# Layer 3 slot path: the order of the last per-tile subtraction on the Scalar engine, the place of the over-range vote on the Tensor engine, and the Vector engine's setup

A Trainium2 kernel in raw Bass, reviewed for correctness before it was run.

## The reference

~~~python
import numpy as np
import jax
import jax.numpy as jnp
def _softmax(x, axis=-1):
    return jax.nn.softmax(x, axis=axis)
def _gelu(x):
    return jax.nn.gelu(x, approximate=True)
def _silu(x):
    return jax.nn.silu(x)
def _sigmoid(x):
    return jax.nn.sigmoid(x)
def _layernorm(x, axis=-1, eps=1e-05):
    m = jnp.mean(x, axis=axis, keepdims=True)
    v = jnp.var(x, axis=axis, keepdims=True)
    return (x - m) / jnp.sqrt(v + eps)
def _scatter_add(tgt, idx, src, axis=0):
    return tgt.at[idx].add(src)
def _segment_sum(src, seg, n):
    return jax.ops.segment_sum(src, seg, n)
kernel_name = 'mk_adj_preln_d4_adj_r2_5a9217'
def setup_inputs(seed: int=0):
    np.random.seed(seed)
    _w = jnp.asarray
    def _rec_inputs():
        import jax
        import jax.numpy as jnp
        _gk = jax.random.key(seed)
        x = 0.0002141 + 1 * jax.random.normal(jax.random.fold_in(_gk, 1), (2048, 128), jnp.float32)
        _a = jax.random.bernoulli(jax.random.fold_in(_gk, 2), 0.000976562, (2048, 2048))
        _af = _a.astype(jnp.float32)
        adj = _af
        return (x, adj)
    x, adj = _rec_inputs()
    def _L0_gnn_setup():
        import jax, jax.numpy as jnp
        import numpy as np
        N = 3072
        IN_F = 128
        OUT_F = 128
        H = 4
        OUT_PER_HEAD = OUT_F // H
        ALPHA = 0.2
        NEG_BIG = -9000000000000000.0
        key = jax.random.key(seed)
        k1, k2, k3, k4 = jax.random.split(key, 4)
        h_mat = jax.random.normal(k1, (N, IN_F), dtype=jnp.float32)
        adj = (jax.random.uniform(k2, (N, N)) < 0.05).astype(jnp.float32)
        weight = jax.random.normal(k3, (IN_F, H * OUT_PER_HEAD), dtype=jnp.float32) * (1.0 / np.sqrt(IN_F))
        att_weight = jax.random.normal(k4, (H, 2 * OUT_PER_HEAD), dtype=jnp.float32) * (1.0 / np.sqrt(OUT_PER_HEAD))
        return {'h_mat': h_mat, 'adj': adj, 'weight': weight, 'att_weight': att_weight}
    _L0_gnn_all = _L0_gnn_setup()
    _L0_gnn_in = {k: v for k, v in _L0_gnn_all.items() if k in ('weight', 'att_weight')}
    del _L0_gnn_all
    def _L1_gnn_setup():
        import jax, jax.numpy as jnp
        import numpy as np
        N, E, D = (4096, 4096, 128)
        key = jax.random.key(seed)
        k1, k2 = jax.random.split(key)
        X = jax.random.normal(k1, (N, D), dtype=jnp.float32)
        H = jax.random.uniform(k2, (N, E), dtype=jnp.float32)
        return {'X': X, 'H': H}
    _L1_gnn_all = _L1_gnn_setup()
    _L1_gnn_in = {k: v for k, v in _L1_gnn_all.items() if k in ()}
    del _L1_gnn_all
    def _L2_gnn_setup():
        import jax, jax.numpy as jnp
        import numpy as np
        N, C_IN, C_OUT, K = (4096, 128, 128, 3)
        key = jax.random.key(seed)
        k1, k2, k3 = jax.random.split(key, 3)
        x = jax.random.normal(k1, (N, C_IN), dtype=jnp.float32)
        L = jax.random.normal(k2, (N, N), dtype=jnp.float32) / np.sqrt(N).astype(np.float32)
        W = jax.random.normal(k3, (K, C_OUT, C_IN), dtype=jnp.float32) / np.sqrt(C_IN).astype(np.float32)
        return {'x': x, 'L': L, 'W': W}
    _L2_gnn_all = _L2_gnn_setup()
    _L2_gnn_in = {k: v for k, v in _L2_gnn_all.items() if k in ('W',)}
    del _L2_gnn_all
    def _L3_gnn_setup():
        import jax, jax.numpy as jnp
        import numpy as np
        N_NODE = 2048
        N_FEA_IN = 128
        N_FEA_OUT = 128
        key = jax.random.key(seed)
        k_x, k_a, k_w, k_att = jax.random.split(key, 4)
        stdv_w = 1.0 / np.sqrt(N_FEA_OUT)
        stdv_a = 1.0 / np.sqrt(2 * N_FEA_OUT)
        X = jax.random.normal(k_x, (N_NODE, N_FEA_IN), dtype=jnp.float32)
        A = jax.random.uniform(k_a, (N_NODE, N_NODE), dtype=jnp.float32)
        W = jax.random.uniform(k_w, (N_FEA_IN, N_FEA_OUT), minval=-stdv_w, maxval=stdv_w, dtype=jnp.float32)
        a = jax.random.uniform(k_att, (1, 2 * N_FEA_OUT), minval=-stdv_a, maxval=stdv_a, dtype=jnp.float32)
        return {'X': X, 'A': A, 'W': W, 'a': a}
    _L3_gnn_all = _L3_gnn_setup()
    _L3_gnn_in = {k: v for k, v in _L3_gnn_all.items() if k in ('W', 'a')}
    del _L3_gnn_all
    return {'x': x, 'adj': adj, 'L0_gnn_weight': _L0_gnn_in['weight'], 'L0_gnn_att_weight': _L0_gnn_in['att_weight'], 'L2_gnn_W': _L2_gnn_in['W'], 'L3_gnn_W': _L3_gnn_in['W'], 'L3_gnn_a': _L3_gnn_in['a']}
def reference(x, adj, L0_gnn_weight, L0_gnn_att_weight, L2_gnn_W, L3_gnn_W, L3_gnn_a):
    import jax
    import jax.numpy as jnp
    def _L0_gnn_ref(h_mat, adj, weight, att_weight):
        import jax, jax.numpy as jnp
        import numpy as np
        N = 3072
        IN_F = 128
        OUT_F = 128
        H = 4
        OUT_PER_HEAD = OUT_F // H
        ALPHA = 0.2
        NEG_BIG = -9000000000000000.0
        n = h_mat.shape[0]
        wh = jnp.matmul(h_mat, weight).reshape(n, H, OUT_PER_HEAD)
        a_src = att_weight[:, :OUT_PER_HEAD]
        a_dst = att_weight[:, OUT_PER_HEAD:]
        logit_parent = jnp.einsum('nhf,hf->nh', wh, a_src)
        logit_child = jnp.einsum('nhf,hf->nh', wh, a_dst)
        e = jax.nn.leaky_relu(logit_parent[:, None, :] + logit_child[None, :, :], ALPHA)
        att = jnp.where(adj[..., None] > 0, e, NEG_BIG)
        att = jax.nn.softmax(att, axis=1)
        h_prime = jnp.einsum('njh,jhf->nhf', att, wh)
        return h_prime.reshape(n, -1)
    def _L1_gnn_ref(X, H):
        import jax, jax.numpy as jnp
        import numpy as np
        N, E, D = (4096, 4096, 128)
        msg = jnp.matmul(H.T, X)
        inv_deg = 1.0 / H.sum(axis=0)
        inv_deg = jnp.where(jnp.isinf(inv_deg), 0.0, inv_deg)
        return msg * inv_deg[:, None]
    def _L2_gnn_ref(x, L, W):
        import jax, jax.numpy as jnp
        import numpy as np
        N, C_IN, C_OUT, K = (4096, 128, 128, 3)
        k = W.shape[0]
        T0 = x
        T1 = L @ x
        out = T0 @ W[0].T
        if k > 1:
            out = out + T1 @ W[1].T
        for j in range(2, k):
            T2 = 2.0 * (L @ T1) - T0
            out = out + T2 @ W[j].T
            T0, T1 = (T1, T2)
        return out
    def _L3_gnn_ref(X, A, W, a):
        import jax, jax.numpy as jnp
        import numpy as np
        N_NODE = 2048
        N_FEA_IN = 128
        N_FEA_OUT = 128
        XW = jnp.matmul(X, W)
        f = W.shape[1]
        s_col = jnp.matmul(XW, a[0, :f])
        s_row = jnp.matmul(XW, a[0, f:])
        Z1 = jax.nn.leaky_relu(s_row[:, None] + s_col[None, :], negative_slope=0.01)
        den = jnp.exp(Z1)
        num = jnp.matmul(A, den)
        att = jnp.where(num != 0, den / jnp.where(num != 0, num, 1.0), 0.0)
        H = jnp.matmul(A, jnp.matmul(att, XW))
        return H
    h = jnp.maximum(_layernorm(x, axis=-1), 0.0)
    x = x + _L0_gnn_ref(h, adj, L0_gnn_weight, L0_gnn_att_weight)
    h = jnp.maximum(_layernorm(x, axis=-1), 0.0)
    x = x + _L1_gnn_ref(h, adj)
    h = jnp.maximum(_layernorm(x, axis=-1), 0.0)
    x = x + _L2_gnn_ref(h, adj, L2_gnn_W)
    h = jnp.maximum(_layernorm(x, axis=-1), 0.0)
    x = x + _L3_gnn_ref(h, adj, L3_gnn_W, L3_gnn_a)
    return x
_drawn_inputs = setup_inputs
def setup_inputs(seed=0):
    import zlib
    import numpy as np
    out = dict(_drawn_inputs(seed))
    spreads = {}
    factors = {'L0_gnn_att_weight': 3.122}
    for name, (base, spread) in spreads.items():
        noise = np.random.default_rng([zlib.crc32(name.encode()), seed]).standard_normal(out[name].shape)
        drawn = base * np.exp(spread * noise) if base else spread * noise
        out[name] = jnp.asarray(drawn.astype(out[name].dtype))
    for name, factor in factors.items():
        out[name] = (out[name] * factor).astype(out[name].dtype)
    return out
~~~

## The kernel before

This version passed the check below.

Parts that the change does not touch are left out, as marked.

~~~python
import concourse.bass as bass
from concourse import mybir
from contextlib import ExitStack
F32 = mybir.dt.float32
F32R = mybir.dt.float32r
I32 = mybir.dt.int32
BF16 = mybir.dt.bfloat16
ALU = mybir.AluOpType
ACT = mybir.ActivationFunctionType
AX_X = mybir.AxisListType.X
P = 128
N = 2048
T = N // P
D = 128
H = 4
F = D // H
F1 = F + 1
HALF = N // 2
HT = T // 2
GT = 4
NG = T // GT
BANK = 512
PW = 3 * D + 2
PC = 3 * D + 1
WC = H * F1 + H
CHUNKS = ((0, 5), (5, 10), (10, 16))
NC = len(CHUNKS)
EPS = 1e-5
TINY = 1.2e-38
KB = 1024
LOW = 1.25
def gnn_stack(nc, x, adj, w0, att0, w2, w3, a3, out):
    ctx = ExitStack()
    with ctx:
        def at(name, kb, shape, dt=F32):
            return nc.alloc_sbuf_tensor_at(name, shape, dt, offset=int((kb + LOW) * KB))
        def sem(name):
            return ctx.enter_context(nc.semaphore(name))
        A = at("A", 0, [P, T, N], BF16)
        ATr = at("ATr", 0, [P, T, HALF], F32R)
        AT = at("AT", 64, [P, T, N], BF16)
        X = at("X", 128, [P, T, D])
        WX = at("WX", 136, [P, T, WC])
        WH = WX[:, :, 0:H * F1].rearrange("p t (h f) -> p t h f", f=F1)
        B = 144.5
# ... lines 46 to 63 left out
        O = at("O", B + 57, [P, T, H, F1])
# ... lines 65 to 67 left out
        G = [at(f"G_{b}", B + 4 * b, [P, T, P], BF16) for b in range(2)]
# ... lines 69 to 98 left out
        XW = at("XW", 204, [P, T, D])
# ... lines 100 to 164 left out
        bank = [ctx.enter_context(nc.psum_tensor(f"bank{i}", [P, BANK], F32)) for i in range(8)]
# ... lines 166 to 271 left out
        CREDIT = {uv_free: 2, p_free: 2, oT_ready: 4, o_turned: 2, o_kept: 2, at_copied: 4, mm_copied: 2,
# ... lines 273 to 286 left out
        def sweep(engine, tile_step):
# ... lines 288 to 292 left out
            for it in range(T - 2, T):
                tile_step(it, it % 2)
        def within(it, ahead):
            return not isinstance(it, int) or 0 <= it + ahead < T
        def rounds(engine, lead, follow):
# ... lines 298 to 342 left out
        def _(pool):
            for free, count in CREDIT.items():
                pool.sem_inc(free, count)
            nc.gpsimd.memset(ones[:, :], 1.0).then_inc(const_ready, 1)
            nc.gpsimd.memset(zeros[:, :], 0.0).then_inc(const_ready, 1)
            nc.gpsimd.memset(power[:, :], -0.5).then_inc(const_ready, 1)
# ... lines 349 to 361 left out
            def diagonal(dst, col, n):
# ... lines 363 to 366 left out
                nc.gpsimd.tensor_tensor(dst[:, :].rearrange("p (t q) -> p t q", q=P),
                                        ident[:, :].unsqueeze(1).to_broadcast([P, 4, P]),
                                        col.unsqueeze(2).to_broadcast([P, 4, P]), ALU.mult).then_inc(diag_ready, 1)
            rstd_of(0)
            pool.wait_ge(logits_ready, 1)
# ... lines 372 to 407 left out
            def row_diagonals(it, b):
                for k, col in enumerate((pcol, mcol)):
# ... lines 410 to 412 left out
                    nc.gpsimd.tensor_tensor(rows[b % 2][:, k, :, :],
                                            ident[:, :].unsqueeze(1).to_broadcast([P, H, P]),
                                            col[:, bass.ds(it, 1), :].rearrange("p o h -> p (o h)").unsqueeze(2)
                                            .to_broadcast([P, H, P]), ALU.mult).then_inc(rows_ready, 1)
            def next_diagonals(it, b):
                if not isinstance(it, int) or it < T - 1:
                    row_diagonals(it + 1, (b + 1) % 4)
            def less_m(it, b):
                pool.wait_ge(m_copied, it + 1)
                pool.wait_ge(zc_leaky, it + 1)
                z = zc[b][:, :, :, :].rearrange("p c h i -> p c (h i)")
                nc.gpsimd.tensor_tensor(z, z, mB[b % 2][:, :].unsqueeze(1).to_broadcast([P, NC, H * P]),
                                        ALU.subtract).then_inc(zc_less, 1)
            def by_slots():
# ... lines 427 to 435 left out
            for k in range(8):
                diagonal(diag3[k % 2], (c3, r3)[k // 4][:, 4 * (k % 4):4 * (k % 4) + 4], n0 + k)
            pool.wait_ge(bc_bank, n0 + 8)
            pool.wait_ge(bc_copied, n0 + 8)
            def over_all3():
                def z_step(jt, s=None):
                    for q in range(2):
# ... lines 443 to 446 left out
                        nc.gpsimd.tensor_tensor(zb[q][:, :, :],
                                                cB3[:, bass.ds(jt * P, P)].unsqueeze(1).to_broadcast([P, HT, P]),
                                                r3[:, HT * q:HT * q + HT].unsqueeze(2).to_broadcast([P, HT, P]),
                                                ALU.add).then_inc(z_ready, 1)
                def lo_step(s, jt, b):
# ... lines 452 to 467 left out
            def z3(it, b):
                pool.wait_ge(att3_ready, 4 * it + 4)
                if not isinstance(it, int):
                    apart(pool)
                nc.gpsimd.tensor_tensor(dTc[b][:, :, :], rB3[:, bass.ds(it * P, P)].unsqueeze(1).to_broadcast([P, T, P]),
                                        c3[:, :].unsqueeze(2).to_broadcast([P, T, P]), ALU.add).then_inc(z3_ready, 1)
            def att3(it, b, c):
                n = 4 * it + c
# ... lines 476 to 484 left out
            def tile3(it, b):
                if within(it, 1):
                    z3(it + 1, 1 - b)
                att3(it, b, 0)
# ... lines 489 to 496 left out
        def _(act):
# ... lines 498 to 622 left out
                        nc.scalar.activation(dT[c][:, :], rB3[:, lo:lo + BANK], ACT.Exp, bias=c3[:, bass.ds(jt, 1)])
                        nc.scalar.activation(dv[c][:, :], rB3[:, lo:lo + BANK], ACT.Exp, bias=c3s[:, bass.ds(jt, 1)],
                                             scale=0.01).then_inc(dT_ready, 1)
                    act.wait_ge(att_free, s + 1)
                    nc.scalar.copy(xwc[b][:, :], XW[:, bass.ds(jt, 1), :].rearrange("p o f -> p (o f)")).then_inc(xw_cur, 1)
                steps(act, den_step, dT_step)
                for q in range(4):
                    act.wait_ge(u_bank, q + 1)
                    nc.scalar.copy(uT[:, q * BANK:(q + 1) * BANK], bank[4 + q][:, :]).then_inc(uT_ready, 1)
                for q in range(4):
                    act.wait_ge(u_turned, q + 1)
                    nc.scalar.copy(Un[:, 4 * q:4 * q + 4, :].rearrange("p t f -> p (t f)"), bank[q][:, :]).then_inc(un_ready, 1)
            def exp_er(it, b):
                act.wait_ge(e3_copied, it + 3)
                if within(it, -2):
                    act.wait_ge(denc_ready, 3 * it - 3)
                nc.scalar.activation(er[b][:, :], rc[b][:, :], ACT.Exp, scale=0.01).then_inc(er_ready, 1)
            def exp_u(it, b, c):
                act.wait_ge(e3_copied, it + 3)
                act.wait_ge(num3_bank, 4 * it + 4)
                nc.scalar.activation(denc[b][:, c, :], cB3[:, :], ACT.Exp, bias=rc[b][:, c:c + 1]).then_inc(u3_ready, 1)
            def exp_ln(it, b, c):
                n = 4 * it + c
                act.wait_ge(num3_bank, n + 9)
                act.wait_ge(att3_used, n + 1)
                nc.scalar.activation(yc[b][c][:, :], bank[c][:, :], ACT.Ln).then_inc(ln_ready, 1)
                act.wait_ge(ln_ready, n + 1)
                nc.scalar.activation(yc[b][c][:, :], yc[b][c][:, :], ACT.Exp, scale=-1.0).then_inc(y_ready, 1)
            def less2(it, c):
                act.wait_ge(t_ready, 4 * it + c + 5)
                nc.scalar.activation(tc[c % 2][:, :], tc[c % 2][:, :], ACT.Identity, bias=minus2[:, :]).then_inc(less2_ready, 1)
            def exp_dT(it, b):
                act.wait_ge(z3_leaky, it + 1)
                z = dTc[b][:, :, :].rearrange("p j i -> p (j i)")
                nc.scalar.activation(z, z, ACT.Exp).then_inc(dT3_ready, 1)
            def tile3(it, b):
                if within(it, 1):
                    exp_er(it + 1, 1 - b)
                for c in range(4):
                    if within(it, 1) and c < NC:
                        exp_u(it + 1, 1 - b, c)
                    if c == 0:
                        exp_dT(it, b)
                    exp_ln(it, b, c)
                    if c > 0:
                        less2(it, c - 1)
                less2(it, 3)
            def by_slots3():
                nc.scalar.preload_act_table_set("natural_log_exp_and_others")
                nc.scalar.activation(E01[:, :], cB3[:, :], ACT.Exp, scale=0.01).then_inc(e01_ready, 1)
                exp_er(0, 0)
                for c in range(NC):
                    exp_u(0, 0, c)
                sweep(act, tile3)
            choose(act, 3, by_slots3, over_all3)
            products(accs3, 3, 3 * D)
        @block.tensor
        def _(pe):
            def turn_h(src, layer, use):
                for t in range(T):
                    pe.wait_ge(h_ready, NG * layer + t // GT + 1)
                    last = nc.tensor.transpose(bank[t // 4][:, P * (t % 4):P * (t % 4) + P], src[:, t, :], ident[:, :])
                    if t % 4 == 3:
                        last.then_inc(hT_banks, 1)
            def broadcast(dg, n, b):
                pe.wait_ge(diag_ready, n + 1)
                if not isinstance(n, int) or n >= 2:
                    pe.wait_ge(bc_copied, n - 1)
                nc.tensor.matmul(bank[4 + b][:, :], ones[:, :], dg[b][:, :], start=True, stop=True).then_inc(bc_bank, 1)
            pe.wait_ge(const_ready, 7)
            turn_h(h0, 0, 0)
            pe.wait_ge(w_loaded, 80)
            for k in range(3):
                last = nc.tensor.transpose(bank[6][:, P * k:P * k + P], W2[:, k, :], ident[:, :])
            last.then_inc(w2T_banks, 1)
            pe.wait_ge(w2_ready, 1)
            for t in range(T):
                pe.wait_ge(hT_ready, t // 4 + 1)
                last = nc.tensor.matmul(bank[4 + t // 4][:, P * (t % 4):P * (t % 4) + P], hT0[:, P * t:P * t + P],
                                        W0[:, :], start=True, stop=True)
                if t % 4 == 3:
                    last.then_inc(proj_banks, 1)
            pe.wait_ge(proj_ready, 4)
            for t in range(T):
                last = nc.tensor.matmul(bank[7][:, 0:H * F1], ones[:, :], WH[:, t, :, :].rearrange("p h f -> p (h f)"),
                                        start=t == 0, stop=t == T - 1)
            last.then_inc(wsum_bank, 1)
            pe.wait_ge(ext_ready, 1)
            nc.tensor.matmul(bank[5][0:2 * H, 0:P], ext[:, :], ident[:, :], start=True, stop=True).then_inc(ext_bank, 1)
            pe.wait_ge(ext_ready, 2)
            nc.tensor.matmul(bank[5][:, 0:2 * H], ones[0:2 * H, :], exd[:, :], start=True, stop=True).then_inc(ext_bank, 1)
            pe.wait_ge(hT_ready, 4)
            pe.wait_ge(wsum_ready, 1)
            with pe.Fori(0, HT) as g:
                for b in range(2):
                    it = 2 * g + b
                    pe.wait_ge(a_ready, it + 1)
# ... lines 720 to 728 left out
                    for jt in range(T):
                        last = nc.tensor.matmul(bank[6 + b][:, jt:jt + 1],
                                                A[:, bass.ds(it, 1), P * jt:P * jt + P].rearrange("p o n -> p (o n)"),
                                                onesb[:, 0:1], start=True, stop=True)
                    last.then_inc(edge_bank, 1)
            pe.wait_ge(pieces0_ready, 1)
            pe.wait_ge(guard_ready, 1)
            nc.tensor.matmul(bank[5][:, 0:P], onesb[:, :], tri[:, :], start=True, stop=True).then_inc(rank_bank, 1)
            pe.wait_ge(some_ready, T + 2)
            someF = some[:, :, :].rearrange("p i j -> p (i j)")
            ranks = bank[4][:, 0:T * T].rearrange("p (i j) -> p i j", j=T)
            nc.tensor.matmul(bank[4][:, 0:T * T], tri[:, :], someF, start=True, stop=False)
            for first, end in CHUNKS:
                for jt in range(first, end - 1):
                    nc.tensor.matmul(ranks[:, :, jt + 1:end], onesb[:, :],
                                     some[:, :, jt:jt + 1].to_broadcast([P, T, end - 1 - jt]), start=False, stop=False)
            nc.tensor.matmul(bank[4][:, 0:T * T], zeros[:, :], someF, start=False, stop=True).then_inc(rank_bank, 1)
            pe.wait_ge(over_ready, 1)
            nc.tensor.matmul(bank[5][:, 0:1], ones[:, :], over[:, :], start=True, stop=True).then_inc(over_bank, 1)
            pe.wait_ge(at_copied, 2 * T + 4)
            def over_all():
                for n in range(16):
                    broadcast(diag, n, n % 2)
                with pe.Fori(0, 2) as g:
                    for e in range(2):
                        for half in range(2):
# ... lines 755 to 768 left out
                            for t in range(HT):
                                last = nc.tensor.matmul(bank[6 + half][:, F1 * t:F1 * t + F1], oT[half][:, P * t:P * t + P],
                                                        ident[0:F1, 0:F1], start=True, stop=True)
                            last.then_inc(o_turned, 1)
            def gather(it, b):
# ... lines 774 to 784 left out
            def broadcast_rows(it, b):
                for k, target in enumerate((bank[4 + 2 * (b % 2)], bank[5])):
# ... lines 787 to 789 left out
                    elif not isinstance(it, int) or it > 0:
                        pe.wait_ge(m_copied, it)
                    nc.tensor.matmul(target[:, :], ones[:, :], rows[b % 2][:, k, :, :].rearrange("p h i -> p (h i)"),
                                     start=True, stop=True).then_inc(rows_bank, 1)
            def prepare(it, b):
                if not isinstance(it, int) or it < T - 1:
# ... lines 796 to 819 left out
                            pe.wait_ge(mm_copied, T * number + GT * q + 2 * g + b + 1)
                            for kt in range(T):
                                last = nc.tensor.matmul(bank[b][:, 0:columns],
                                                        adjacency[:, kt, bass.ds((GT * q + 2 * g + b) * P, P)],
                                                        pieces[:, kt, 0:columns], start=kt == 0, stop=kt == T - 1)
                            last.then_inc(mm_bank, 1)
                    if turn is not None and q >= 1:
                        turn(q - 1)
                    if turn is not None and q >= 2:
                        project(q - 2)
                if turn is not None:
                    project(NG - 2)
                    turn(NG - 1)
                    project(NG - 1)
            def turn_group(layer, use):
                def run(q):
                    pe.wait_ge(h_ready, NG * layer + q + 1)
                    if q >= 2:
                        pe.wait_ge(hT_ready, 4 * use + q - 1)
                    for k in range(GT):
                        last = nc.tensor.transpose(bank[2 + q % 2][:, P * k:P * k + P], h1[:, GT * q + k, :], ident[:, :])
                    last.then_inc(hT_banks, 1)
                return run
            def project2(q):
                pe.wait_ge(hT_ready, 4 + q + 1)
                for t in range(GT * q, GT * q + GT):
                    if t >= 4:
                        pe.wait_ge(proj_ready, 4 + t - 3)
                    k = t % GT
                    nc.tensor.matmul(bank[4 + t % 4][:, 0:3 * D], hTs[q % 2][:, P * k:P * k + P],
                                     W2[:, :, :].rearrange("p k o -> p (k o)"), start=True, stop=True).then_inc(proj_banks, 1)
            def project3(q):
                pe.wait_ge(hT_ready, 8 + q + 1)
                for k in range(GT):
                    last = nc.tensor.matmul(bank[4 + q][:, P * k:P * k + P], hTs3[q % 2][:, P * k:P * k + P],
                                            W3[:, :], start=True, stop=True)
                last.then_inc(proj_banks, 1)
            product(A, pcs, 0, PC, turn_group(2, 1), project2)
            product(AT, pcs2, 1, 3 * D)
            pe.wait_ge(proj_ready, 4 + T)
            product(AT, pcs, 2, 3 * D, turn_group(3, 2), project3)
            pe.wait_ge(proj_ready, 8 + T)
            for k in range(8):
                broadcast(diag3, 48 + k, k % 2)
            pe.wait_ge(bc_copied, 56)
            pe.wait_ge(over_ready, 2)
            nc.tensor.matmul(bank[7][:, 0:1], ones[:, :], over3[:, :], start=True, stop=True).then_inc(over_bank, 1)
            def over_all3():
                for c in range(4):
                    last = nc.tensor.matmul(bank[4 + c][:, :], zeros[:, :], zeros[:, 0:1].to_broadcast([P, BANK]),
                                            start=True, stop=False)
                def num_step(s, jt, b):
                    pe.wait_ge(lo_ready, 2 * s + 2)
                    pe.wait_ge(num_free, 2 * s + 2)
                    for kt in range(T):
                        if isinstance(s, int) and s % T == 0:
                            pe.wait_ge(atr_ready, s + kt + 1)
                        for part, den in enumerate((den_hi, den_lo)):
                            for c in range(2):
                                last = nc.tensor.matmul(bank[2 * b + c][:, :], den[b][:, kt, :],
                                                        ATr[:, kt, BANK * c:BANK * c + BANK],
                                                        start=kt == 0 and part == 0, stop=kt == T - 1 and part == 1)
                                if kt == T - 1 and part == 1:
                                    last.then_inc(num_bank, 1)
                def u_step(s, jt, b, half):
                    pe.wait_ge(xw_cur, s + 1)
                    for c in range(2):
                        pe.wait_ge(att_ready, 2 * s + c + 3)
                        last = nc.tensor.matmul(bank[4 + 2 * half + c][:, :], xwc[b][:, :], mx[c][:, :], start=False,
                                                stop=False)
                    last.then_inc(att_free, 1)
                steps(pe, num_step, u_step)
                for c in range(4):
                    nc.tensor.matmul(bank[4 + c][:, :], zeros[:, :], zeros[:, 0:1].to_broadcast([P, BANK]),
                                     start=False, stop=True).then_inc(u_bank, 1)
                pe.wait_ge(num_free, 4 * T + 4)
                for t in range(T):
                    pe.wait_ge(uT_ready, t // 4 + 1)
                    last = nc.tensor.transpose(bank[t // 4][:, P * (t % 4):P * (t % 4) + P], uT[:, P * t:P * t + P],
                                               ident[:, :])
                    if t % 4 == 3:
                        last.then_inc(u_turned, 1)
            def gather3(it, b):
                pe.wait_ge(g3_ready, it + 1)
                pe.wait_ge(e3_copied, it + 1)
                for c, (first, end) in enumerate(CHUNKS):
                    for jt in range(first, end):
                        nc.tensor.matmul(bank[4 + b][:, P * c:P * c + P], G3[b][:, jt, :],
                                         AT[:, jt, bass.ds(it * P, P)], start=jt == first, stop=jt == end - 1 and c > 0)
                    if c == 0:
                        nc.tensor.matmul(bank[4 + b][:, 0:P], Eb[:, bass.ds(it, 1), :].rearrange("p o s -> p (o s)"),
                                         identb[:, :], start=False, stop=True)
                    for jt in range(first, end):
                        last = nc.tensor.matmul(bank[4 + b][:, P * NC + 3 * c:P * NC + 3 * c + 3], G3[b][:, jt, :],
                                                rp[:, jt, :], start=jt == first, stop=jt == end - 1)
                last.then_inc(g3_used, 1)
            def num3(it, b, c):
# ... lines 917 to 932 left out
            def tile3(it, b):
                for c in range(4):
                    num3(it, b, c)
                    if within(it, -1):
                        u3(it - 1, 1 - b, c)
                if within(it, 2):
                    gather3(it + 2, b)
            def by_slots3():
                pe.wait_ge(rp_ready, 5)
                gather3(0, 0)
                gather3(1, 1)
# ... lines 944 to 949 left out
        def _(dve):
# ... lines 951 to 1000 left out
            for k, col in enumerate((pcol, ccol)):
                then(nc.vector.tensor_tensor(pr, WH[:, :, :, 0:F],
                                             attB[:, :, F * k:F * k + F].unsqueeze(1).to_broadcast([P, T, H, F]), ALU.mult))
                then(nc.vector.tensor_reduce(col[:, :, :], pr, AX_X, ALU.add))
            then(nc.vector.tensor_copy(c1col[:, :, :].rearrange("p h t -> p t h"), ccol[:, :, :]))
# ... lines 1006 to 1021 left out
            def leaky_sum(c):
                then(nc.vector.tensor_tensor(cmax[:, :, :], pcol[:, :, :], c, ALU.add))
                then(nc.vector.tensor_scalar(tcol[:, :, :], cmax[:, :, :], 0.2, None, ALU.mult))
                then(nc.vector.tensor_tensor(mcol[:, :, :], cmax[:, :, :], tcol[:, :, :], ALU.max))
            leaky_sum(ctop[:, :].unsqueeze(1).to_broadcast([P, T, H]))
            dve.sem_inc(guard_ready, 1)
            for it in range(T):
# ... lines 1029 to 1044 left out
            then(nc.vector.tensor_tensor(over[:, :], over[:, :], spread[:, H:H + 1], ALU.max))
            dve.sem_inc(over_ready, 1)
            nc.vector.tensor_copy(slotb[:, :, :], slots[:, :, :]).then_inc(choice, 1)
            dve.wait_ge(over_bank, 1)
            nc.vector.tensor_scalar(dense[:, :], bank[5][:, 0:1], 0.0, None, ALU.is_gt).then_inc(choice, 1)
            def finish(o):
                Ow, Osw = (t[:, :, :, :].rearrange("p t h f -> p t (h f)") for t in (o, Os))
                then(nc.vector.tensor_scalar(tcol[:, :, :].unsqueeze(3), o[:, :, :, F:F1], 0.0, None, ALU.is_equal))
                then(nc.vector.tensor_scalar(mk[:, :], tcol[:, :, 0:1].rearrange("p t o -> p (t o)"), 1.0, None,
                                             ALU.subtract))
                then(nc.vector.tensor_tensor(Os[:, :, :, :], tcol[:, :, :].unsqueeze(3).to_broadcast([P, T, H, F1]),
                                             wsum[:, :, :].unsqueeze(1).to_broadcast([P, T, H, F1]), ALU.mult))
                then(nc.vector.tensor_tensor(Ow, Ow, Osw, ALU.add))
                then(nc.vector.reciprocal(tcol[:, :, :].unsqueeze(3), o[:, :, :, F:F1]))
                then(nc.vector.tensor_tensor(o[:, :, :, 0:F], o[:, :, :, 0:F],
                                             tcol[:, :, :].unsqueeze(3).to_broadcast([P, T, H, F]), ALU.mult))
                X4 = X[:, :, :].rearrange("p t (h f) -> p t h f", h=H)
                then(nc.vector.tensor_tensor(X4, X4, o[:, :, :, 0:F], ALU.add))
            def over_all():
# ... lines 1064 to 1072 left out
                then(nc.vector.tensor_tensor(cmax[:, :, :], cmax[:, :, :],
                                             cmin[:, :].unsqueeze(1).to_broadcast([P, T, H]), ALU.add))
                leaky_sum(cmax[:, :, :])
                dve.wait_ge(pieces0_ready, 17)
# ... lines 1077 to 1107 left out
            def one_hot(it, b):
                dve.wait_ge(gathered, it + 1)
                if not isinstance(it, int):
                    apart(dve)
                nc.vector.tensor_tensor(G[b % 2][:, :, :], iota[:, :].unsqueeze(1).to_broadcast([P, T, P]),
                                        slotb[:, bass.ds(it, 1), :].rearrange("p o j -> p (o j)").unsqueeze(2)
                                        .to_broadcast([P, T, P]), ALU.is_equal).then_inc(g_ready, 1)
            def edges_and_leaky(it, b):
# ... lines 1116 to 1124 left out
            def mask(it, b):
                dve.wait_ge(zc_exp, it + 1)
                dve.wait_ge(e_copied, it + 3)
                nc.vector.tensor_tensor(zc[b][:, :, :, :], zc[b][:, :, :, :],
                                        ATc[b % 2][:, :, :].unsqueeze(2).to_broadcast([P, NC, H, P]),
                                        ALU.min).then_inc(pc_ready, 1)
            def by_slots():
# ... lines 1132 to 1152 left out
            def layer1(q):
# ... lines 1154 to 1156 left out
                then(nc.vector.tensor_scalar(inv[:, gq], dg, 0.0, None, ALU.is_equal))
                then(nc.vector.tensor_tensor(deg[:, gq], dg, inv[:, gq], ALU.add))
                then(nc.vector.reciprocal(deg[:, gq], deg[:, gq]))
                then(nc.vector.tensor_scalar(inv[:, gq], dg, 0.0, None, ALU.not_equal))
                then(nc.vector.tensor_tensor(inv[:, gq], inv[:, gq], deg[:, gq], ALU.mult))
                join(accs, 0, q, sg)
                then(nc.vector.tensor_tensor(sg[:, :, :], sg[:, :, :], inv[:, gq].unsqueeze(2).to_broadcast([P, GT, D]),
                                             ALU.mult))
                then(nc.vector.tensor_tensor(X[:, gq, :], X[:, gq, :], sg[:, :, :], ALU.add))
# ... lines 1166 to 1189 left out
            def logits3(q):
                dve.wait_ge(proj_ready, 4 + T + q + 1)
                for k, col in enumerate((c3, r3)):
                    then(nc.vector.tensor_tensor(pr3[:, :, :], XW[:, group(q), :],
                                                 a3B[:, k:k + 1, :].to_broadcast([P, GT, D]), ALU.mult))
# ... lines 1195 to 1202 left out
            then(nc.vector.tensor_tensor(inv[:, :], c3[:, :], c3[:, :], ALU.mult))
            then(nc.vector.tensor_tensor(deg[:, :], r3[:, :], r3[:, :], ALU.mult))
            then(nc.vector.tensor_tensor(inv[:, :], inv[:, :], deg[:, :], ALU.max))
            then(nc.vector.tensor_reduce(over3[:, :], inv[:, :], AX_X, ALU.max))
            then(nc.vector.tensor_scalar(over3[:, :], over3[:, :], 100.0, None, ALU.is_gt))
            nc.vector.tensor_tensor(over3[:, :], over3[:, :], over[:, :], ALU.max).then_inc(over_ready, 1)
            dve.wait_ge(over_bank, 2)
            nc.vector.tensor_scalar(dense3[:, :], bank[7][:, 0:1], 0.0, None, ALU.is_gt).then_inc(choice, 1)
            def over_all3():
# ... lines 1212 to 1237 left out
                dve.wait_ge(un_ready, 4)
            def one_hot3(it, b):
                dve.wait_ge(g3_used, it + 1)
                if not isinstance(it, int):
                    apart(dve)
                nc.vector.tensor_tensor(G3[b][:, :, :], iota[:, :].unsqueeze(1).to_broadcast([P, T, P]),
                                        slotb[:, bass.ds(it, 1), :].rearrange("p o j -> p (o j)").unsqueeze(2)
                                        .to_broadcast([P, T, P]), ALU.is_equal).then_inc(g3_ready, 1)
            def edges3(it, b):
# ... lines 1247 to 1249 left out
                pieces = bank[4 + b][:, NC * P:NC * P + 3 * NC].rearrange("p (c k) -> p c k", k=3)
                r_of = rc[b][:, :].unsqueeze(2)
                if within(it, -2):
                    dve.wait_ge(u3_ready, 3 * it - 3)
                nc.vector.tensor_copy(r_of, pieces[:, :, 2:3]).then_inc(rc_seq, 1)
                dve.wait_ge(rc_seq, 3 * it + 1)
                nc.vector.tensor_tensor(r_of, r_of, pieces[:, :, 1:2], ALU.add).then_inc(rc_seq, 1)
                dve.wait_ge(rc_seq, 3 * it + 2)
                nc.vector.tensor_tensor(r_of, r_of, pieces[:, :, 0:1], ALU.add).then_inc(rc_seq, 1)
                dve.wait_ge(rc_seq, 3 * it + 3)
                dve.sem_inc(e3_copied, 1)
            def den3(it, b, c):
                dve.wait_ge(er_ready, it + 1)
                dve.wait_ge(u3_ready, 3 * it + c + 1)
                nc.vector.scalar_tensor_tensor(denc[b][:, c, :], E01[:, :], er[b][:, c:c + 1], denc[b][:, c, :],
                                               ALU.mult, ALU.max).then_inc(denc_ready, 1)
            def times_y(it, b, c):
                n = 4 * it + c
                dve.wait_ge(y_ready, n + 1)
                dve.wait_ge(att3_ready, n + 7)
                nc.vector.tensor_tensor(tc[c % 2][:, :], bank[c][:, :], yc[b][c][:, :], ALU.mult).then_inc(t_ready, 1)
            def leaky3(it, b):
                dve.wait_ge(z3_ready, it + 1)
                z = dTc[b][:, :, :].rearrange("p j i -> p (j i)")
                nc.vector.scalar_tensor_tensor(z, z, 0.01, z, ALU.mult, ALU.max).then_inc(z3_leaky, 1)
            def keep3(it, b):
                dve.wait_ge(att3_used, 4 * it + 12)
                if not isinstance(it, int):
                    apart(dve)
                nc.vector.tensor_tensor(Un[:, bass.ds(it, 1), :].rearrange("p o f -> p (o f)"), bank[6 + b][:, 0:D],
                                        mk[:, bass.ds(it, 1)].to_broadcast([P, D]), ALU.mult).then_inc(un3_kept, 1)
            def tile3(it, b):
                if within(it, 2):
                    one_hot3(it + 2, b)
                for c in range(4):
                    if within(it, 1):
                        if c < NC:
                            den3(it + 1, 1 - b, c)
                        else:
                            leaky3(it + 1, 1 - b)
                    times_y(it, b, c)
                    if c == 2 and within(it, 2):
                        edges3(it + 2, b)
                if within(it, -1):
                    keep3(it - 1, 1 - b)
            def by_slots3():
                nc.vector.tensor_copy(rp[:, :, 0:1], r3[:, :].unsqueeze(2)).then_inc(rp_ready, 1)
                nc.vector.memset(Eb[:, :, :], 0.0).then_inc(rp_ready, 1)
                dve.wait_ge(rp_ready, 2)
                nc.vector.tensor_tensor(r3[:, :].unsqueeze(2), r3[:, :].unsqueeze(2), rp[:, :, 0:1],
                                        ALU.subtract).then_inc(rp_ready, 1)
                dve.wait_ge(rp_ready, 3)
                nc.vector.tensor_copy(rp[:, :, 1:2], r3[:, :].unsqueeze(2)).then_inc(rp_ready, 1)
                nc.vector.tensor_scalar(Eb[:, :, P - 1:P], mk[:, :].unsqueeze(2), 1.0, None, ALU.add)
                dve.wait_ge(rp_ready, 4)
                nc.vector.tensor_tensor(rp[:, :, 2:3], r3[:, :].unsqueeze(2), rp[:, :, 1:2],
                                        ALU.subtract).then_inc(rp_ready, 1)
                one_hot3(0, 0)
                one_hot3(1, 1)
                edges3(0, 0)
                dve.wait_ge(e01_ready, 1)
                for c in range(NC):
                    den3(0, 0, c)
                edges3(1, 1)
                leaky3(0, 0)
                sweep(dve, tile3)
                keep3(T - 1, 1)
                dve.wait_ge(un3_kept, T + 2)
            choose(dve, 3, by_slots3, over_all3)
            for q in range(NG):
                split(Un[:, group(q), :], pcs3, q, rest3)
            for q in range(NG):
                dve.wait_ge(mm_copied, 3 * T + GT * q + GT + 2)
                join(accs3, 3, q, s3)
                nc.vector.tensor_tensor(X[:, group(q), :], X[:, group(q), :], s3[:, :, :], ALU.add).then_inc(x_final, 1)
                dve.wait_ge(x_final, q + 1)
_INS = ["x", "adj", "L0_gnn_weight", "L0_gnn_att_weight", "L2_gnn_W", "L3_gnn_W", "L3_gnn_a"]
def kernel(**inputs):
    import numpy as np
    import concourse.bacc as bacc
    from concourse import mybir as mb
    from concourse.bass_utils import run_bass_kernel_spmd
    nc = bacc.Bacc("TRN2", target_bir_lowering=False, num_devices=1, dynamic_dma_scratch_size=1024)
    arrays, args = {}, []
    for name in _INS:
        a = np.ascontiguousarray(inputs[name])
        arrays[f"in_{name}"] = a
        args.append(nc.dram_tensor(f"in_{name}", a.shape, mb.dt.from_np(a.dtype), kind="ExternalInput").ap())
    args.append(nc.dram_tensor("out_0", (N, D), mb.dt.float32, kind="ExternalOutput").ap())
    gnn_stack(nc, *args)
    r = run_bass_kernel_spmd(nc, [arrays], core_ids=[0])
    return r.results[0]["out_0"]
~~~

## The change

The change shortens the start and the steady state of the layer 3 slot path. On the Scalar engine the fourth `less2` of a tile moves into the next tile, so that `exp_er` and the first `exp_u` of the following tile need not queue behind it. On the Tensor engine the vote over `over3` goes ahead of the eight row broadcasts, so the Vector engine learns its branch early and builds one-hots and the split of `r3` while the broadcasts run. The residual of `r3` now goes into `deg`, which leaves `r3` intact for the diagonals that Pool is still building.

~~~diff
--- before.py
+++ after.py
@@ -661,20 +661,22 @@
                 for c in range(4):
                     if within(it, 1) and c < NC:
                         exp_u(it + 1, 1 - b, c)
                     if c == 0:
+                        if within(it, -1):
+                            less2(it - 1, 3)
                         exp_dT(it, b)
                     exp_ln(it, b, c)
                     if c > 0:
                         less2(it, c - 1)
-                less2(it, 3)
             def by_slots3():
                 nc.scalar.preload_act_table_set("natural_log_exp_and_others")
                 nc.scalar.activation(E01[:, :], cB3[:, :], ACT.Exp, scale=0.01).then_inc(e01_ready, 1)
                 exp_er(0, 0)
                 for c in range(NC):
                     exp_u(0, 0, c)
                 sweep(act, tile3)
+                less2(T - 1, 3)
             choose(act, 3, by_slots3, over_all3)
             products(accs3, 3, 3 * D)
         @block.tensor
         def _(pe):
@@ -858,13 +860,13 @@
             product(AT, pcs2, 1, 3 * D)
             pe.wait_ge(proj_ready, 4 + T)
             product(AT, pcs, 2, 3 * D, turn_group(3, 2), project3)
             pe.wait_ge(proj_ready, 8 + T)
+            pe.wait_ge(over_ready, 2)
+            nc.tensor.matmul(bank[7][:, 0:1], ones[:, :], over3[:, :], start=True, stop=True).then_inc(over_bank, 1)
             for k in range(8):
                 broadcast(diag3, 48 + k, k % 2)
             pe.wait_ge(bc_copied, 56)
-            pe.wait_ge(over_ready, 2)
-            nc.tensor.matmul(bank[7][:, 0:1], ones[:, :], over3[:, :], start=True, stop=True).then_inc(over_bank, 1)
             def over_all3():
                 for c in range(4):
                     last = nc.tensor.matmul(bank[4 + c][:, :], zeros[:, :], zeros[:, 0:1].to_broadcast([P, BANK]),
                                             start=True, stop=False)
@@ -1292,20 +1294,20 @@
                         edges3(it + 2, b)
                 if within(it, -1):
                     keep3(it - 1, 1 - b)
             def by_slots3():
+                one_hot3(0, 0)
                 nc.vector.tensor_copy(rp[:, :, 0:1], r3[:, :].unsqueeze(2)).then_inc(rp_ready, 1)
                 nc.vector.memset(Eb[:, :, :], 0.0).then_inc(rp_ready, 1)
                 dve.wait_ge(rp_ready, 2)
-                nc.vector.tensor_tensor(r3[:, :].unsqueeze(2), r3[:, :].unsqueeze(2), rp[:, :, 0:1],
+                nc.vector.tensor_tensor(deg[:, :].unsqueeze(2), r3[:, :].unsqueeze(2), rp[:, :, 0:1],
                                         ALU.subtract).then_inc(rp_ready, 1)
                 dve.wait_ge(rp_ready, 3)
-                nc.vector.tensor_copy(rp[:, :, 1:2], r3[:, :].unsqueeze(2)).then_inc(rp_ready, 1)
+                nc.vector.tensor_copy(rp[:, :, 1:2], deg[:, :].unsqueeze(2)).then_inc(rp_ready, 1)
                 nc.vector.tensor_scalar(Eb[:, :, P - 1:P], mk[:, :].unsqueeze(2), 1.0, None, ALU.add)
                 dve.wait_ge(rp_ready, 4)
-                nc.vector.tensor_tensor(rp[:, :, 2:3], r3[:, :].unsqueeze(2), rp[:, :, 1:2],
+                nc.vector.tensor_tensor(rp[:, :, 2:3], deg[:, :].unsqueeze(2), rp[:, :, 1:2],
                                         ALU.subtract).then_inc(rp_ready, 1)
-                one_hot3(0, 0)
                 one_hot3(1, 1)
                 edges3(0, 0)
                 dve.wait_ge(e01_ready, 1)
                 for c in range(NC):
~~~

## The check

The check is the build for the chip, then a run in the instruction-level simulator with its race detector on. The run must end, and the outputs must be finite and agree with the reference within bounds. The ways it can end:

A. it passes
B. a data race: two accesses to the same memory (SBUF, PSUM or DRAM) that nothing orders, a PSUM bank conflict among them
C. a semaphore race: a wait that different increments can meet, or an increment or clear that is not ordered with a wait and can change what the wait sees
D. deadlock or hang: instructions wait on each other for ever, whether the build finds the cycle, the simulator stops, or the run times out
E. NaN or inf turns up in an output or on the way
F. wrong values: finite, but they differ from the reference by more than the check allows
G. a read of memory that was never written or still holds another tile's data, or an access out of bounds
H. the build refuses the kernel: no space, an operand or instruction that the hardware rules do not allow, or a check of the builder such as low-precision accumulation
I. the chip stops the program with an error

## The review, before the run

**Deferred `less2` (ACT).** The new order in tile `it` is `exp_er(it+1)`, `exp_u(it+1, 0)`, `less2(it-1, 3)`, `exp_dT(it)`, then the rest. A cycle would need one of the first two to depend on `less2(it-1, 3)`.
- `exp_er(it+1)` waits `e3_copied >= it+4`. With the apparent credit of 2 that is `edges3(it+1)`, issued in DVE tile `it-1` after `times_y(it-1, 2)`.
- That `times_y` waits `att3_ready >= n+7`, which with credit 8 is `att3(it-1, 0)`. `edges3(it+1)` also needs `gather3(it+1)`, which follows `u3(it-2, 3)` on PE and so needs `less2(it-2, 3)`. All of these are issued earlier on ACT.
- `exp_u(it+1, 0)` waits `num3_bank >= 4it+8`, the value `exp_ln(it-1, 3)` has already waited for.
- `less2(it-1, 3)` waits `t_ready >= 4it+4`, met by `times_y(it-1, 3)`. That needs `leaky3(it)`, hence `z3(it)`, hence `att3(it-2, 3)`, hence `less2(it-2, 3)`, which is one ACT tile earlier.

No cycle appears. `tc[1]` is next written by `times_y(it, 1)`, whose `att3_ready` wait covers `att3(it-1, 3)`, so a late `less2` cannot be overwritten.

**Counts.** `within(it, -1)` skips tile 0. Tiles 1 to 15 issue the fourth call for tiles 0 to 14, and `less2(T - 1, 3)` after `sweep` issues the last. That gives 64 increments in the old sequence.

**Vote before broadcasts (PE).** `bank[7]` last held the fourth group of `project3`. `pe.wait_ge(proj_ready, 8 + T)` still precedes the vote, so that bank has been copied out. The broadcasts write banks 4 and 5 while DVE reads bank 7, so no bank is shared; the Trainium skill (PSUM — Partial Sum Buffer) counts collisions per bank and quadrant. PE's next writes to bank 7 come after `choose`, which follows `choice`.

A deadlock would need DVE to copy the broadcasts before raising `over_ready`. The visible DVE lines from `inv = c3*c3` to the vote contain no such wait. ACT reads `cB3` first in `by_slots3` with no visible wait, which suggests that ACT is the copier.

**Lost implication.** Value 3 of `choice` used to imply `bc_copied` 56, and it no longer does. Pool waits `bc_copied, n0 + 8` explicitly, and PE waits 56. If ACT copies, its last `bc_bank` wait follows a broadcast that waited `bc_copied` 54. That covers copies 0 to 5, so all four `cB3` pieces are ordered before `E01`. Only Pool reads `rB3` on this path.

**DVE starting early.** DVE can now write `G3[0]`, `G3[1]`, `Eb`, `rp` and `deg` while Pool reads `c3` and `r3` and PE reads `diag3`.
- The old in-place write to `r3` would race with diagonals 4 to 7; `deg` removes that.
- `cB3`, `rB3` and `c3` live alongside `G3` and `Eb` later, so they should not share bytes with them.
- Earlier matmul reads of `pcs` and `hTs3` precede the vote in PE order.
- `edges3(0, 0)` still waits for PE's gather, after the broadcasts.

**The split.** `rp[..., 0]`, the residual in `deg`, `rp[..., 1]` and `rp[..., 2]` give the old arithmetic. The old reads of `deg` are closed by `then(...)`. The `rp_ready` sequence remains 1 to 5, with waits at 2, 3 and 4. `one_hot3(0, 0)` needs only the `g3_used` credit, `iota` and `slotb`. No visible reader uses the old residual in `r3`.

**Least trust.** SBUF is placed by hand and the offsets of `diag3`, `G3`, `Eb`, `rp` and `deg` are not shown. If `diag3` shares bytes with `G3` or `Eb`, the earlier start is a race. If `deg` shares bytes with a slot-path buffer such as `E01`, that is also a race or corruption. `deg` is already used beside the broadcasts, and the move off `r3` shows that this overlap was considered.

A 0.74, B 0.13, C 0.02, D 0.05, E 0.01, F 0.03, G 0.01, H 0.01, I 0.00

Forecast: A

## The result

The version passed the check.

## An earlier try

An earlier version of this change failed with a data race:

~~~text
RaceCondition: Single-core race (core 0)
READ(r3_211) without proper synchronization with prior op WRITE(r3_211) which is DVE instruction #517, but this READ is only synchronized with DVE instructions through #512.
Prior Instruction I-13269 : DVE TensorTensor wait:S[rp_ready]>=2 out=[dt.float32@r3_211_set:[[16, 128], [1, 16]]] in=[dt.float32@r3_211_set:[[16, 128], [1, 16]], dt.bfloat16@rp_174_set:[[48, 128], [3, 16]]] op=AluOpType.subtract  update:S[rp_ready]++1
Current Instruction I-744 :  PL TensorTensor wait:S[bc_bank]>=51 out=[dt.float32@diag3_0_131_set:[[512, 128], [1, 512]]] in=[dt.float32@ident_167_set:[[128, 128], [0, 4], [1, 128]], dt.float32@r3_211_set:[[16, 128], [1, 4], [0, 128]]] op=AluOpType.mult  update:S[diag_ready]++1
~~~

From that version to this one:

~~~diff
--- before.py
+++ after.py
@@ -1293,25 +1293,25 @@
                     if c == 2 and within(it, 2):
                         edges3(it + 2, b)
                 if within(it, -1):
                     keep3(it - 1, 1 - b)
             def by_slots3():
                 one_hot3(0, 0)
                 nc.vector.tensor_copy(rp[:, :, 0:1], r3[:, :].unsqueeze(2)).then_inc(rp_ready, 1)
                 nc.vector.memset(Eb[:, :, :], 0.0).then_inc(rp_ready, 1)
                 dve.wait_ge(rp_ready, 2)
-                nc.vector.tensor_tensor(r3[:, :].unsqueeze(2), r3[:, :].unsqueeze(2), rp[:, :, 0:1],
+                nc.vector.tensor_tensor(deg[:, :].unsqueeze(2), r3[:, :].unsqueeze(2), rp[:, :, 0:1],
                                         ALU.subtract).then_inc(rp_ready, 1)
                 dve.wait_ge(rp_ready, 3)
-                nc.vector.tensor_copy(rp[:, :, 1:2], r3[:, :].unsqueeze(2)).then_inc(rp_ready, 1)
+                nc.vector.tensor_copy(rp[:, :, 1:2], deg[:, :].unsqueeze(2)).then_inc(rp_ready, 1)
                 nc.vector.tensor_scalar(Eb[:, :, P - 1:P], mk[:, :].unsqueeze(2), 1.0, None, ALU.add)
                 dve.wait_ge(rp_ready, 4)
-                nc.vector.tensor_tensor(rp[:, :, 2:3], r3[:, :].unsqueeze(2), rp[:, :, 1:2],
+                nc.vector.tensor_tensor(rp[:, :, 2:3], deg[:, :].unsqueeze(2), rp[:, :, 1:2],
                                         ALU.subtract).then_inc(rp_ready, 1)
                 one_hot3(1, 1)
                 edges3(0, 0)
                 dve.wait_ge(e01_ready, 1)
                 for c in range(NC):
                     den3(0, 0, c)
                 edges3(1, 1)
                 leaky3(0, 0)
                 sweep(dve, tile3)
~~~

## Which parts matter

Each of these was run through the same check:

- the change without its part at lines 862 to 862 (from `for k in range(8):`) of the kernel before: deadlocked ("DeadlockException: Deadlock detected! / simulate(): machine quiescent with 6 timeline(s) still parked — deadlock: /   core 0 I-12954: parked on SemWait { wait: SyncWait { sync_type: semaphore, id: 130, ant_name: Some("over_bank"), wait_mode: sem_ge_imm, wait_value: Some(2), wait_reg: None }, receive_overhead_ns: 7 }")
- the change without its part at lines 865 to 866 (from `pe.wait_ge(over_ready, 2)`) of the kernel before: failed with a data race ("PsumBankConflict: PSUM bank conflict (core 0): PE WRITE(bank7) and the earlier DVE READ(bank7) both use PSUM bank 7, partitions 0-31, and nothing orders them: the earlier instruction is DVE instruction #513 and engine PE is only synchronized with DVE instructions through #512. Two engines may not access one 2048-byte PSUM bank within the same 32-partition quadrant at the same time, reads included and whether or not their bytes overlap (here partitions 0-127 on DVE and 0-127 on PE): the bank is one single-ported RAM per partition and the hardware does not")
- the change without its part at lines 1296 to 1307 (from `nc.vector.tensor_copy(rp[:, :, 0:1], r3[:, :].unsqueeze(2)).then_inc(r`) of the kernel before: failed with a data race ("RaceCondition: Single-core race (core 0) / READ(r3_211) without proper synchronization with prior op WRITE(r3_211) which is DVE instruction #516, but this READ is only synchronized with DVE instructions through #512. / Prior Instruction I-13267 : DVE TensorTensor wait:S[rp_ready]>=2 out=[dt.float32@r3_211_set:[[16, 128], [1, 16]]] in=[dt.float32@r3_211_set:[[16, 128], [1, 16]], dt.bfloat16@rp_174_set:[[48, 128], [3, 16]]] op=AluOpType.subtract  update:S[rp_ready]++1")

## Why

**The vote moved ahead of the broadcasts, and what that cost.** Before the change, PE passed `pe.wait_ge(bc_copied, 56)` and only then issued the vote. `dve.wait_ge(over_bank, 2)` on DVE therefore stood behind all eight broadcasts, and so behind Pool's eight diagonals. With the vote in front, that implied order is gone. DVE can enter `by_slots3` while Pool is still in `for k in range(8):`, and `k` from 4 to 7 reads `r3`.

The old second step of the split wrote `r3` in place. The earlier try kept that write and failed: Pool's READ of `r3`, an `ALU.mult` into `diag3_0`, was synchronized with DVE only through #512, while the subtract was #517. Leaving out the whole part at lines 1296 to 1307 fails the same way with the subtract at #516. So moving `one_hot3(0, 0)` to the front neither causes nor cures the race.

The cure is the destination `deg`. After it, `r3` is only read in the visible lines of the split. The three `rp` pieces keep their arithmetic: rounded `r3`, rounded residual in `deg`, and the remainder of that. The waits on `rp_ready` at 2, 3 and 4 still separate each producer from its reader. `deg`'s last visible earlier use feeds the `over3` chain on the same engine, through `then(...)`.

**Bank 7.** `project3(3)` wrote bank 7. `pe.wait_ge(proj_ready, 8 + T)` is 24, which is 4 + 16 + 4 over the three projections, and it still precedes the vote. The broadcasts use `bank[4 + b]` with `b` 0 or 1, so DVE can read bank 7 beside them.

Keeping the old vote as well as the new one failed with a PSUM bank conflict. PE's second write to bank 7 met DVE's read, #513, with PE synchronized only through #512. So on PE nothing between the new vote and the old place waits for DVE's read, and nothing there may touch bank 7. In this version nothing does.

**Exactly one vote.** With neither copy of the vote, the run deadlocked on `over_bank` at 2. In code order DVE raises `over_ready` and then waits at `dve.wait_ge(over_bank, 2)`. PE, with no vote left, goes on to the broadcasts and never raises the count. This is a missing producer rather than a cycle.

**The deferred `less2`.** The count stays at 64: tiles 1 to 15 issue the fourth call for tiles 0 to 14, and `less2(T - 1, 3)` issues the last, waiting `t_ready` 68. `within(it, -1)` excludes tile 0 only if tile 0 is a Python integer, because a runtime `it` always passes it. PE's `tile3` already relies on the same test for `u3(it - 1, ...)`.

One slip is easy here, and it was not run: dropping the call after `sweep`, which leaves 63 increments.

The buffer `tc[1]` is next written by `times_y(it, 1)`. With the credit of 8 that the other waits suggest, its wait on `att3_ready` covers `att3(it-1, 3)`, which follows the late subtraction.

**Not settled.** No run isolates the `less2` move. Its freedom from a cycle rests on the passing run and on a reading that depends on lines left out. The SBUF offsets of `diag3`, `G3`, `Eb`, `rp` and `deg` are not shown; the passing run reported no race on them. The failures at the `r3` write show DVE in `by_slots3`; `over_all3` after the moved vote is not shown to have run.

## On a chip

The pass says nothing of whether the earlier start saves time: by the Trainium skill (SBUF — State Buffer), a Vector instruction with two SBUF inputs, as `one_hot3` has, contends with a GpSimd instruction that reads SBUF, as Pool's diagonals do. That cost is waiting, not wrong data, and nothing shown measures it. Whether `over_all3` holds after the moved vote also stays open; that rests on the code and on the lack of a run.

## The review in hindsight

The forecast was right. The deciding step was to ask what the old place of the vote had implied, and to answer "The old in-place write to `r3` would race with diagonals 4 to 7; `deg` removes that." The earlier try and the run without the split's part both confirm the race, and the pass that `deg` removes it. The section on bank 7 was sound too, and the run with two votes shows how narrow that place is.

Two steps were weaker than they read. "the move off `r3` shows that this overlap was considered" is no argument about addresses: keeping `r3` intact says nothing of whether `diag3` shares bytes with `G3` or `deg` with another buffer. That doubt was closed only by the pass, since the offsets are in lines left out. And "`within(it, -1)` skips tile 0" fits the pass but holds only when tile 0 is a Python integer; the review could have closed this from PE's `tile3`, which guards `u3(it - 1, ...)` with the same test.

## What to carry to other kernels

When a handshake is moved earlier, list everything that its old place ordered by implication, and look for in-place writes that now run beside another engine's reads. Here the update of `r3` was safe only because the vote stood behind the broadcasts, and a separate destination replaced that order. When an instruction that writes a PSUM bank is moved, make sure that exactly one copy remains: none left the reader waiting for ever, and two hit the reader's bank.
